# A change to a kernel

A Trainium2 kernel in raw Bass. Each change is traced through the code before it is run; then its result is given, and at the end why.

## The inputs

From the reference program:

~~~python
kernel_name = 'mk_seq_postln_d1_jaxref_r4_a4bc7a'
~~~

The reference program's inputs, by name, type and shape:

~~~text
L0_attn_x: float32 [8, 2048, 256]
L0_attn_W_in: float32 [256, 1024]
L0_attn_conv_w: float32 [512, 1, 4]
L0_attn_conv_b: float32 [512]
L0_attn_W_xproj: float32 [512, 33]
L0_attn_A_log: float32 [512, 16]
L0_attn_D: float32 [512]
L0_attn_W_out: float32 [512, 256]
L0_ffn_w_gate: float32 [704, 256]
L0_ffn_w_up: float32 [704, 256]
L0_ffn_w_down: float32 [256, 704]
~~~

## The kernel

This version passes the check below. Parts that the changes do not touch are left out, as marked.

~~~python
from contextlib import ExitStack
import concourse.bass as bass
from concourse import mybir
ALU = mybir.AluOpType
ACT = mybir.ActivationFunctionType
AX_X = mybir.AxisListType.X
F32 = mybir.dt.float32
F32R = mybir.dt.float32r
BF16 = mybir.dt.bfloat16
I32 = mybir.dt.int32
P = 128
TPS = 4
ST = TPS * P
EPS = 1e-5
QB = 16
TWO22 = 4194304.0
TIE = 1.0 - 2.0 ** -24
HALF_STEP = 1.5 * TWO22
NO_SIGN = 0x7FFFFFFF
def at_least(eng, sem, value):
    if isinstance(value, int) and value <= 0:
        return
    eng.wait_ge(sem, value)
def capped(value, top):
    return min(value, top) if isinstance(value, int) else value
def block_kernel(nc, x, W_in, conv_w, conv_b, W_xproj, D_skip, W_out, w_gate, w_up, w_down, out):
    B, L, DM = x.shape
    DI = W_in.shape[1] // 2
    NS = (W_xproj.shape[1] - 1) // 2
    NX = W_xproj.shape[1]
    KC = conv_w.shape[2]
    FF = w_gate.shape[0]
    KM = DM // P
    NB = DI // P
    SPS = L // ST
    NSUP = B * SPS
    NT = NSUP * TPS
    FC = FF // P
    FR = FF - FC * P
    H3 = 3 * NS
    QX = DM // QB
    QH = FF // QB
    assert NB == TPS and SPS == TPS and KM == 2 and KC == 4 and FR == 64 and FC == 5
    xf = x.rearrange("b (s t p) d -> (b s) p t d", t=TPS, p=P)
    xtile = x.rearrange("b (n p) d -> (b n) p d", p=P)
    of = out.rearrange("b (n p) d -> (b n) p d", p=P)
    with ExitStack() as ctx:
        def sb(name, shape, dt=F32):
            return ctx.enter_context(nc.sbuf_tensor(name, shape, dt))
        def sem(name):
            return ctx.enter_context(nc.semaphore(name))
# ... lines 52 to 54 left out
        wgu_lo = sb("wgu_lo", [P, KM, 2 * FF], F32R)
        wd_hi = sb("wd_hi", [P, FC + 1, DM], F32R)
        wd_lo = sb("wd_lo", [P, FC + 1, DM], F32R)
        wout = sb("wout", [P, NB, DM])
        wxp = sb("wxp", [P, NB, NX])
        cw = sb("cw", [P, NB, KC])
        cb = sb("cb", [P, NB])
        dsk = sb("dsk", [P, NB])
        ident = sb("ident", [P, P])
        nhalf = sb("nhalf", [P, 1])
        warm = sb("warm", [P, 1])
        szr = sb("szr", [P, NB, SPS, ST])
        xcr = sb("xcr", [P, NB, SPS, ST])
        ctr = sb("ctr", [H3, SPS, ST], F32R)
        r1 = sb("r1", [P, TPS, DM])
        xin = sb("xin", [P, TPS, DM])
        xt_hi = sb("xt_hi", [P, KM, ST], F32R)
        xt_lo = sb("xt_lo", [P, KM, ST], F32R)
        xps = sb("xps", [P, KC - 1 + ST])
        hist = sb("hist", [P, NB, KC - 1])
        acc = sb("acc", [P, ST])
        xcs = sb("xcs", [P, 2, ST])
        xct = sb("xct", [P, TPS, DI])
        ssm = sb("ssm", [P, TPS, NX])
        sp = sb("sp", [P, 3, TPS])
        delta = sb("delta", [P, TPS])
        dB = sb("dB", [P, TPS, H3])
        ccat = sb("ccat", [P, TPS, H3])
        hacc = sb("hacc", [H3, DI])
        hcat = sb("hcat", [H3, DI], F32R)
        g = sb("g", [P, 2, NB, ST])
        xres = sb("xres", [P, 2, DM])
        st1 = sb("st1", [P, 6])
        mv1 = sb("mv1", [P, 2])
        rs1 = sb("rs1", [P, 1])
        nm1 = sb("nm1", [P, 1])
        xv = sb("xv", [P, DM])
        xbig = sb("xbig", [P, DM])
        xnq = sb("xnq", [P, DM], BF16)
        xqs = sb("xqs", [P, DM])
        xqT = sb("xqT", [P, 2 * KM, P], F32R)
        qsx = sb("qsx", [P, 3, QX])
        hbuf = sb("hbuf", [P, FF + (FC + 1) * P])
        hnq = sb("hnq", [P, FF], BF16)
        hqT = sb("hqT", [P, 2 * (FC + 1), P], F32R)
        qsh = sb("qsh", [P, 3, QH])
        r2 = sb("r2", [P, DM])
        st2 = sb("st2", [P, 6])
        mv2 = sb("mv2", [P, 2])
        rs2 = sb("rs2", [P, 1])
        nm2 = sb("nm2", [P, 1])
        outb = sb("outb", [P, 2, DM])
        pgu = ctx.enter_context(nc.psum_tensor("pgu", [P, 3 * 512], F32))
        pa = ctx.enter_context(nc.psum_tensor("pa", [P, 512], F32))
        pb = ctx.enter_context(nc.psum_tensor("pb", [P, 512], F32))
        pc = ctx.enter_context(nc.psum_tensor("pc", [P, 512], F32))
        pd = ctx.enter_context(nc.psum_tensor("pd", [P, 512], F32))
        pe_ = ctx.enter_context(nc.psum_tensor("pe_", [P, 512], F32))
# ... lines 113 to 115 left out
        id_ready = sem("id_ready")
        wq_link = sem("wq_link")
        wq_ready = sem("wq_ready")
        wt_pe = sem("wt_pe")
        wt_hi = sem("wt_hi")
        wt_lo = sem("wt_lo")
        win_h = sem("win_h")
        win_l = sem("win_l")
        xin_landed = sem("xin_landed")
        xt_pe = sem("xt_pe")
        xt_h = sem("xt_h")
        xt_l = sem("xt_l")
        xp_pe = sem("xp_pe")
        xp_copied = sem("xp_copied")
        hist_set = sem("hist_set")
        tap_done = sem("tap_done")
        conv = sem("conv")
        xc_ready = sem("xc_ready")
        xc_saved = [sem("xc_saved0"), sem("xc_saved1")]
        xct_pe = sem("xct_pe")
        xct_copied = sem("xct_copied")
        ssm_pe = sem("ssm_pe")
        ssm_added = sem("ssm_added")
        z_pe = sem("z_pe")
        z_ready = sem("z_ready")
        sp_link = sem("sp_link")
        d_ready = sem("d_ready")
        dB_ready = sem("dB_ready")
        cc_hi = sem("cc_hi")
        cc_ready = sem("cc_ready")
        h_pe = sem("h_pe")
# ... lines 147 to 162 left out
        r1_ready = sem("r1_ready")
        xq_link = sem("xq_link")
        xbig_ready = sem("xbig_ready")
        xprod_done = sem("xprod_done")
        xq_pe = sem("xq_pe")
        xqT_hi = sem("xqT_hi")
        xqT_lo = sem("xqT_lo")
        gu_pe = sem("gu_pe")
        sg_ready = sem("sg_ready")
        h_done = sem("h_done")
        hq_link = sem("hq_link")
# ... lines 174 to 187 left out
        NWEIGHTS = 11
        flat_sz = szr[:, :, :, :].rearrange("p a b c -> p (a b c)")
        flat_xc = xcr[:, :, :, :].rearrange("p a b c -> p (a b c)")
        GW = (FC + 1) * DM
# ... lines 192 to 198 left out
        wsmall = g[:, 0, 0, :]
        def blocks(ap):
            return ap.rearrange("p (n k) -> p n k", k=QB)
        def spread(ap):
            return ap.unsqueeze(2).broadcast_to([P, ap.shape[1], QB])
        def walk(body, fori, last=1):
# ... lines 205 to 218 left out
        def wait_apart(eng, *waits):
            waits = [(sm, v if isinstance(v, int) else eng.to_reg(v)) for sm, v in waits
                     if not (isinstance(v, int) and v <= 0)]
            eng.wait_ge(id_ready, 2)
            for sm, v in waits:
                eng.wait_ge(sm, v)
        def exists(number, top=NT):
            return not isinstance(number, int) or 0 <= number < top
        def ring_place(s, j):
            if j > 0:
                return j - 1, s
            return NB - 1, ((s + SPS - 1) % SPS if isinstance(s, int) else s - 1)
        def late_y(j, s):
            return j == 0 and isinstance(s, int) and s == 0
        def tail_here(j, s, sg):
            return exists(sg - 1, NSUP) and j == (0 if late_y(0, s) else 1)
        block = ctx.enter_context(nc.Block())
        @block.sync
        def _(q):
# ... lines 238 to 247 left out
            q.dma_start(wxp[:, :, :], W_xproj.rearrange("(c p) n -> p c n", p=P)).then_inc(w_landed, 16)
            q.dma_start(cw[:, :, :], conv_w.rearrange("(c p) a k -> p c (a k)", p=P)).then_inc(w_landed, 16)
            with nc.allow_non_contiguous_dma(reason="512 values, once"):
                q.dma_start(cb[:, :], conv_b.rearrange("(c p) -> p c", p=P)).then_inc(w_landed, 16)
                q.dma_start(dsk[:, :], D_skip.rearrange("(c p) -> p c", p=P)).then_inc(w_landed, 16)
            q.dma_start(xin[:, :, :], xf[0]).then_inc(xin_landed, 16)
            def body(i, sg, b, s):
                for j in range(TPS):
                    u, w = 4 * sg + j, 4 * i + j
                    v, to, tz = u - 1, w - 4, w - 8
                    if exists(to + 1):
                        at_least(q, r_done, to)
                        q.dma_start(xres[:, (j + 1) % 2, :], xtile[to + 1])\
                            .then_inc(xres_landed[(j + 1) % 2], 16)
                    if j == 1 and exists(sg, NSUP) and not (isinstance(sg, int) and sg == NSUP - 1):
                        q.wait_ge(xt_pe, 2 * sg + 2)
                        q.dma_start(xin[:, :, :], xf[sg + 1]).then_inc(xin_landed, 16)
                    if exists(v):
                        jb, sb_ = ring_place(s, j)
                        wait_apart(q, (xc_ready, v + 1), (yd_done, w))
                        q.dma_start(xcr[:, jb, sb_, :], xcs[:, jb % 2, :]).then_inc(xc_saved[jb % 2], 16)
                    if exists(tz):
# ... lines 270 to 275 left out
        def _(pool):
            pool.memset(ident[:, :], 0.0).then_inc(id_zero, 1)
            pool.wait_ge(id_zero, 1)
            pool.affine_select(out=ident[:, :], in_=ident[:, :], compare_op=ALU.not_equal, fill=1.0,
                               base=0, pattern=[[-1, P]], channel_multiplier=1).then_inc(id_ready, 1)
            pool.memset(nhalf[:, :], -0.5).then_inc(id_ready, 1)
            pool.wait_ge(w_landed, 16 * NWEIGHTS)
            pool.wait_ge(win_h, 1)
            pool.tensor_tensor(win_lo[:, :, :].rearrange("p k n -> p (k n)"), raw_in,
                               win_hi[:, :, :].rearrange("p k n -> p (k n)"), ALU.subtract)\
                .then_inc(win_l, 1)
            def gate(i, j, s, w):
                pool.wait_ge(yd_done, w + 1)
                pool.wait_ge(z_ready, w + 1)
                pool.tensor_tensor(g[:, s % 2, j, :], g[:, s % 2, j, :], szr[:, j, s, :], ALU.mult)\
                    .then_inc(g_ready, 1)
            def body(i, sg, b, s):
                for j in range(TPS):
                    u, w = 4 * sg + j, 4 * i + j
                    v, to, tx, tg, td, tz = u - 1, w - 4, w - 5, w - 6, w - 7, w - 8
                    p1, p2 = exists(sg, NSUP), exists(i, NSUP)
                    if p2 and not late_y(j, s):
                        gate(i, j, s, w)
                    if exists(tx):
                        pool.wait_ge(xq_link, 6 * tx + 6)
                        at_least(pool, xq_pe, tx)
                        pool.tensor_tensor(blocks(xqs[:, :]), blocks(xnq[:, :]), spread(qsx[:, 1, :]),
                                           ALU.mult).then_inc(xprod_done, 1)
                    if j == 0 and exists(v):
                        st = sg - 1
                        wait_apart(pool, (ssm_added, 4 * st + 4), (ct_pe, st))
                        c_in = ssm[:, :, 1 + NS:NX]
                        c2 = ccat[:, :, :].rearrange("p t (a n) -> p t a n", a=3)
                        pool.tensor_copy(c2[:, :, 0, :].bitcast(F32R), c_in)
                        pool.tensor_copy(c2[:, :, 2, :].bitcast(F32R), c_in).then_inc(cc_hi, 1)
                        pool.wait_ge(cc_hi, st + 1)
                        pool.tensor_tensor(c2[:, :, 1, :].bitcast(F32R), c_in, c2[:, :, 0, :], ALU.subtract)\
                            .then_inc(cc_ready, 1)
                    if exists(to):
                        wait_apart(pool, (mv1_done, to + 1), (r1_ready, to))
                        pool.tensor_scalar(rs1[:, :], mv1[:, 1:2], EPS, None, ALU.add).then_inc(rs1_eps, 1)
                        pool.wait_ge(rs1_eps, to + 1)
                        pool.tensor_tensor(rs1[:, :], rs1[:, :], nhalf[:, :], ALU.pow).then_inc(rs1_done, 1)
                        wait_apart(pool, (rs1_done, to + 1))
                        pool.tensor_scalar(nm1[:, :], mv1[:, 0:1], rs1[:, :], -1.0, ALU.mult, ALU.mult)\
                            .then_inc(nm1_done, 1)
                    if p1:
                        wait_apart(pool, (conv, 3 * u))
                        if isinstance(s, int) and s == 0:
                            pool.memset(xps[:, 0:KC - 1], 0.0).then_inc(hist_set, 1)
                        else:
                            pool.tensor_copy(xps[:, 0:KC - 1], hist[:, j, :]).then_inc(hist_set, 1)
                        wait_apart(pool, (hist_set, u + 1), (xp_copied, u + 1), (xc_ready, u))
                        pool.tensor_copy(hist[:, j, :], xps[:, ST:ST + KC - 1])
                        pool.tensor_scalar(acc[:, :], xps[:, KC - 1:KC - 1 + ST], cw[:, j, KC - 1:KC],
                                           cb[:, j:j + 1], ALU.mult, ALU.add).then_inc(tap_done, 1)
                    if exists(tg):
                        pool.wait_ge(hq_link, 6 * tg + 6)
                        pool.tensor_tensor(blocks(hbuf[:, FF:2 * FF]), blocks(hnq[:, :]),
                                           spread(qsh[:, 1, :]), ALU.mult).then_inc(hprod_done, 1)
                    if exists(td):
                        wait_apart(pool, (mv2_done, td + 1), (out_ready, td))
                        pool.tensor_scalar(rs2[:, :], mv2[:, 1:2], EPS, None, ALU.add).then_inc(rs2_eps, 1)
                        pool.wait_ge(rs2_eps, td + 1)
                        pool.tensor_tensor(rs2[:, :], rs2[:, :], nhalf[:, :], ALU.pow).then_inc(rs2_done, 1)
                        wait_apart(pool, (rs2_done, td + 1))
                        pool.tensor_scalar(nm2[:, :], mv2[:, 0:1], rs2[:, :], -1.0, ALU.mult, ALU.mult)\
                            .then_inc(nm2_done, 1)
                    if p2 and late_y(j, s):
                        gate(i, j, s, w)
            walk(body, pool.Fori)
        def weight_groups():
            groups = []
            for n, base in ((0, 0), (1, FF)):
                for k in range(KM):
                    rows = [(c, P if c < FC else FR) for c in range(FC + 1)]
                    for part in (rows[0:4], rows[4:]):
                        pieces = [(quant_w[n][0:m, c * DM + k * P:c * DM + (k + 1) * P], m)
                                  for c, m in part]
                        width = sum(m for _, m in part)
                        lo = base + part[0][0] * P
                        groups.append((P, pieces, wgu_hi[:, k, lo:lo + width], wgu_lo[:, k, lo:lo + width]))
            for c in range(FC + 1):
                m = P if c < FC else FR
                pieces = [(quant_w[2][:, h * FF + c * P:h * FF + c * P + m], P) for h in range(KM)]
                groups.append((m, pieces, wd_hi[0:m, c, :], wd_lo[0:m, c, :]))
            return groups
        W_GROUPS = weight_groups()
        W_NEEDS = [1] * 4 + [2] * 4 + [3] * (FC + 1)
        @block.tensor
        def _(pe):
            pe.wait_ge(id_ready, 2)
            for n, (rows, pieces, _, _) in enumerate(W_GROUPS):
# ... lines 369 to 372 left out
                for src, m in pieces:
                    mm = pe.transpose(bank[0:rows, at:at + m], src, ident[0:src.shape[0], 0:src.shape[0]])
                    at += m
                mm.then_inc(wt_pe, 1)
            pe.wait_ge(wt_lo, len(W_GROUPS))
            pe.wait_ge(win_l, 1)
            pe.wait_ge(w_landed, 16 * NWEIGHTS)
            def split_product(bank, n, pairs):
                for m, (lhsT, rhs) in enumerate(pairs):
                    mm = pe.matmul(bank, lhsT, rhs, start=(m == 0), stop=(m == len(pairs) - 1))
                return mm
            def y_product(j, s, b, i, w, ssm_before):
                wait_apart(pe, (h_ready, b + 1), (ct_ready, i + 1), (yd_done, w), (ssm_added, ssm_before))
                pe.matmul(pc[:, :], hcat[:, j * P:(j + 1) * P], ctr[:, s, :], start=True, stop=True)\
                    .then_inc(y_pe, 1)
            def projection(bank, cols):
                return split_product(bank, ST, [(win_hi[:, k, cols], xt_hi[:, k, :]) for k in range(KM)]
                                     + [(win_hi[:, k, cols], xt_lo[:, k, :]) for k in range(KM)]
                                     + [(win_lo[:, k, cols], xt_hi[:, k, :]) for k in range(KM)])
            def z_product(j, s, u, sg):
                at_least(pe, z_ready, u)
                if j == 0:
                    pe.wait_ge(xt_l, 2 * sg + 2)
                projection(pb[:, :], slice(DI + j * P, DI + (j + 1) * P)).then_inc(z_pe, 1)
            def partial_state(sg, y_before):
                pe.wait_ge(dB_ready, sg)
                pe.wait_ge(xct_copied, 4 * sg)
                pe.wait_ge(ssm_added, 4 * sg)
                at_least(pe, yd_done, y_before)
                for t in range(TPS):
                    mm = pe.matmul(pc[0:H3, :], dB[:, t, :], xct[:, t, :],
                                   start=(t == 0), stop=(t == TPS - 1))
                mm.then_inc(h_pe, 1)
            def transposed_c(sg, xp_before, xct_before):
                wait_apart(pe, (cc_ready, sg), (xp_copied, xp_before), (xct_copied, xct_before))
                for t in range(TPS):
                    mm = pe.transpose(pa[0:H3, t * P:(t + 1) * P], ccat[:, t, :], ident[:, :])
                mm.then_inc(ct_pe, 1)
            def output_projection(i, j, s, to, td):
                pe.wait_ge(g_ready, 4 * i)
                at_least(pe, hqT_hi, 2 * td + 2)
                at_least(pe, hqT_lo, 2 * td + 2)
                at_least(pe, r_done, to)
                for c in range(NB):
                    mm = pe.matmul(pd[:, 0:DM], g[:, (s + 1) % 2, c, j * P:(j + 1) * P],
                                   wout[:, c, :], start=(c == 0), stop=(c == NB - 1))
                mm.then_inc(o_pe, 1)
            def transposed_x(td, tx):
                pe.wait_ge(xprod_done, tx + 1)
                at_least(pe, hqT_hi, 2 * td + 1)
                at_least(pe, hqT_lo, 2 * td + 1)
                at_least(pe, xqT_lo, tx)
                for c in range(KM):
                    mm = pe.transpose(pe_[:, c * P:(c + 1) * P], xqs[:, c * P:(c + 1) * P], ident[:, :])
                mm.then_inc(xq_pe, 1)
            def transposed_conv(j, jb, sg, u, v, p1):
                pe.wait_ge(xc_ready, v + 1)
                if p1:
                    pe.wait_ge(xp_copied, u + 1)
                if j == 1:
                    at_least(pe, ct_ready, sg)
                for t in range(TPS):
                    mm = pe.transpose(pa[:, t * P:(t + 1) * P], xcs[:, jb % 2, t * P:(t + 1) * P],
                                      ident[:, :])
                mm.then_inc(xct_pe, 1)
            def state_projection(j, jb, s, sg, v, w):
                pe.wait_ge(xc_ready, v + 1)
                at_least(pe, yd_done, w if late_y(j, s) else w + 1)
                at_least(pe, ssm_added, v)
                if j == 1:
                    at_least(pe, h_added, sg)
                for t in range(TPS):
                    mm = pe.matmul(pc[:, t * NX:(t + 1) * NX], xcs[:, jb % 2, t * P:(t + 1) * P],
                                   wxp[:, jb, :], start=True, stop=True)
                mm.then_inc(ssm_pe, 1)
            def down_projection(to, td):
                pe.wait_ge(hqT_hi, 2 * td + 2)
                pe.wait_ge(hqT_lo, 2 * td + 2)
                pe.wait_ge(r_done, capped(to + 1, NT))
                pairs = []
                for c in range(FC + 1):
                    m_ = P if c < FC else FR
                    pairs += [(hqT[0:m_, c, :], wd_hi[0:m_, c, :]),
                              (hqT[0:m_, c, :], wd_lo[0:m_, c, :]),
                              (hqT[0:m_, FC + 1 + c, :], wd_hi[0:m_, c, :])]
                split_product(pd[:, 0:DM], DM, pairs).then_inc(dn_pe, 1)
            def body(i, sg, b, s):
                for j in range(TPS):
# ... lines 461 to 464 left out
                    if j == 0 and p1:
# ... lines 466 to 468 left out
                        for k in range(KM):
                            for t in range(TPS):
                                mm = pe.transpose((pa, pb)[k][:, t * P:(t + 1) * P],
                                                  xin[:, t, k * P:(k + 1) * P], ident[:, :])
                            mm.then_inc(xt_pe, 1)
                    if p2 and not late_y(j, s):
                        y_product(j, s, b, i, w, capped(v, NT))
                    if exists(tg):
# ... lines 477 to 479 left out
                        for lo in range(0, 2 * FF, 512):
# ... lines 481 to 484 left out
                            mm = split_product(pgu[:, lo:hi_], hi_ - lo, pairs)
                        mm.then_inc(gu_pe, 1)
                    if exists(td):
                        pe.wait_ge(hprod_done, td + 1)
                        at_least(pe, xqT_hi, capped(tx, NT))
                        at_least(pe, xqT_lo, capped(tx, NT))
                        for n in range(4):
                            mm = pe.transpose(pe_[:, n * P:(n + 1) * P],
                                              hbuf[:, FF + n * P:FF + (n + 1) * P], ident[:, :])
                        mm.then_inc(hq_pe, 1)
                        at_least(pe, r_done, capped(to, NT))
                        at_least(pe, r2_done, td)
                        for n in range(4, FC + 1):
                            mm = pe.transpose(pd[:, (n - 4) * P:(n - 3) * P],
                                              hbuf[:, FF + n * P:FF + (n + 1) * P], ident[:, :])
                        mm.then_inc(hq_pe, 1)
                    if p1:
                        if j == 0:
# ... lines 503 to 505 left out
                        if j == 1 and late_y(0, s):
                            at_least(pe, ct_ready, sg)
                        projection(pa[:, :], slice(j * P, (j + 1) * P)).then_inc(xp_pe, 1)
                    if not late_y(j, s) and p1:
                        z_product(j, s, u, sg)
# ... lines 511 to 535 left out
        def _(act):
            act.wait_ge(w_landed, 16 * NWEIGHTS)
            act.activation(win_hi[:, :, :].rearrange("p k n -> p (k n)"), raw_in, ACT.Copy).then_inc(win_h, 1)
            for n, (rows, pieces, hi, _) in enumerate(W_GROUPS):
                act.wait_ge(wt_pe, n + 1)
                act.activation(hi, (pa, pb)[n % 2][0:rows, 0:hi.shape[1]], ACT.Copy).then_inc(wt_hi, 1)
            def silu_table():
                act.activation(warm[:, :], ident[:, 0:1], ACT.Silu)
            def silu_z(i, j, s, u, w):
                act.wait_ge(z_pe, u + 1)
                if exists(i, NSUP):
                    act.wait_ge(g_ready, w + 1)
                act.activation(szr[:, j, s, :], pb[:, :], ACT.Silu).then_inc(z_ready, 1)
            def xc_copy(j, jb, v):
                act.wait_ge(xct_pe, v + 1)
                act.activation(xct[:, :, jb * P:(jb + 1) * P],
                               pa[:, :].rearrange("p (t n) -> p t n", t=TPS), ACT.Copy)\
                    .then_inc(xct_copied, 1)
            def c_copy(j, s, sg):
                act.wait_ge(ct_pe, sg)
                act.activation(ctr[:, ring_place(s, 0)[1], :], pa[0:H3, :], ACT.Copy).then_inc(ct_ready, 1)
            def softplus(sg):
                st = sg - 1
                act.wait_ge(ssm_added, 4 * st + 4)
                at_least(act, d_ready, st)
                act.activation(sp[:, 0, :], ssm[:, :, 0], ACT.Abs).then_inc(sp_link, 1)
                act.wait_ge(sp_link, 3 * st + 1)
                act.activation(sp[:, 1, :], sp[:, 0, :], ACT.Exp, scale=-1.0).then_inc(sp_link, 1)
                act.wait_ge(sp_link, 3 * st + 2)
                act.activation(sp[:, 2, :], sp[:, 1, :], ACT.Ln, bias=1.0).then_inc(sp_link, 1)
            def body(i, sg, b, s):
                for j in range(TPS):
                    u, w = 4 * sg + j, 4 * i + j
                    v, to, tx, tg, td, tz = u - 1, w - 4, w - 5, w - 6, w - 7, w - 8
                    p1 = exists(sg, NSUP)
                    jb = (j - 1) % NB
                    if j == 0 and p1:
                        for k in range(KM):
                            act.wait_ge(xt_pe, 2 * sg + k + 1)
                            act.activation(xt_hi[:, k, :], (pa, pb)[k][:, :], ACT.Copy).then_inc(xt_h, 1)
                    if exists(td):
                        act.wait_ge(hq_pe, 2 * td + 1)
                        act.activation(hqT[:, 0:4, :], pe_[:, :].rearrange("p (c n) -> p c n", c=4), ACT.Copy)\
                            .then_inc(hqT_hi, 1)
                        act.wait_ge(hq_pe, 2 * td + 2)
                        act.activation(hqT[:, 4:6, :], pd[:, 0:2 * P].rearrange("p (c n) -> p c n", c=2),
                                       ACT.Copy).then_inc(hqT_hi, 1)
                    if exists(tg):
                        act.wait_ge(gu_pe, tg + 1)
                        at_least(act, hq_link, 6 * tg)
                        act.activation(hbuf[:, 0:FF], pgu[:, 0:FF], ACT.Silu).then_inc(sg_ready, 1)
                    if exists(tx):
                        act.wait_ge(xq_link, 6 * tx + 4)
                        act.activation(xbig[:, :], xv[:, :], ACT.Abs, scale=TWO22).then_inc(xbig_ready, 1)
                    if exists(v):
                        act.wait_ge(conv, 3 * v + 3)
                        at_least(act, ssm_pe, v - 1)
                        at_least(act, xc_saved[jb % 2], 16 * (2 * (sg - (1 if j == 0 else 0)) + jb // 2))
                        act.activation(xcs[:, jb % 2, :], acc[:, :], ACT.Silu).then_inc(xc_ready, 1)
                    if p1:
                        act.wait_ge(xp_pe, u + 1)
                        at_least(act, conv, 3 * u)
                        at_least(act, tap_done, u)
                        act.activation(xps[:, KC - 1:KC - 1 + ST], pa[:, :], ACT.Copy).then_inc(xp_copied, 1)
                    if not late_y(j, s) and p1:
                        silu_z(i, j, s, u, w)
                    if exists(tx):
                        act.wait_ge(xq_pe, tx + 1)
                        act.activation(xqT[:, 0:KM, :], pe_[:, 0:DM].rearrange("p (c n) -> p c n", c=KM), ACT.Copy)\
                            .then_inc(xqT_hi, 1)
                    if exists(tz):
                        act.wait_ge(nm2_done, tz + 1)
                        at_least(act, out_saved[j % 2], 16 * (2 * i + j // 2 - 4))
                        act.activation(outb[:, j % 2, :], r2[:, :], ACT.Identity, bias=nm2[:, :],
                                       scale=rs2[:, :]).then_inc(out_ready, 1)
                    if j != 1 and exists(v):
                        xc_copy(j, jb, v)
                    if j == 0 and exists(v) and late_y(j, s):
                        softplus(sg)
                    if exists(tg):
                        act.wait_ge(hq_link, 6 * tg + 4)
                        act.activation(hbuf[:, 0:FF], hbuf[:, FF:2 * FF], ACT.Abs, scale=TWO22)\
                            .then_inc(hbig_ready, 1)
                    if j == 1 and tail_here(j, s, sg):
# ... lines 620 to 622 left out
                    if j == 0 and tail_here(j, s, sg):
                        c_copy(j, s, sg)
                    if late_y(j, s) and p1:
                        silu_z(i, j, s, u, w)
                    if exists(to):
                        act.wait_ge(nm1_done, to + 1)
                        act.activation(r1[:, j, :], r1[:, j, :], ACT.Identity, bias=nm1[:, :], scale=rs1[:, :])\
                            .then_inc(r1_ready, 1)
                    if j == 0 and exists(v) and not late_y(j, s):
# ... lines 632 to 635 left out
        def _(dve):
            def q_absmax(src, small):
                return dve.tensor_reduce(small[0], blocks(src), AX_X, ALU.max, apply_absolute_value=True)
            def q_scale(small):
                return dve.tensor_scalar(small[1], small[0], 1.0 / 6.0, 1e-12, ALU.mult, ALU.max)
            def q_inverse(small):
                return dve.reciprocal(small[2], small[1])
            def q_divide(src, small, v):
                return dve.scalar_tensor_tensor(blocks(v), blocks(src), -TIE, spread(small[2]),
                                                ALU.mult, ALU.mult)
            def q_add(v, big):
                return dve.scalar_tensor_tensor(v, big, HALF_STEP, v, ALU.max, ALU.add)
            def q_take(v, big, q):
                return dve.scalar_tensor_tensor(q, big, HALF_STEP, v, ALU.max, ALU.subtract)
            dve.memset(raw_g[FR:P, FC * DM:GW], 0.0)
            dve.memset(raw_u[FR:P, FC * DM:GW], 0.0).then_inc(w_zero, 1)
            dve.memset(hacc[:, :], 0.0).then_inc(w_zero, 1)
            dve.memset(hbuf[:, 2 * FF:FF + (FC + 1) * P], 0.0).then_inc(w_zero, 1)
# ... lines 654 to 656 left out
            def wlink(ins):
                count[0] += 1
                ins.then_inc(wq_link, 1)
                dve.wait_ge(wq_link, count[0])
# ... lines 661 to 680 left out
            def y_skip(i, j, s, w):
                dve.wait_ge(y_pe, w + 1)
                dve.wait_ge(xc_saved[j % 2], 16 * (2 * i + j // 2 + 1))
                at_least(dve, o_pe, 4 * i - 4)
                dve.scalar_tensor_tensor(g[:, s % 2, j, :], xcr[:, j, s, :], dsk[:, j:j + 1], pc[:, :],
                                         ALU.mult, ALU.add).then_inc(yd_done, 1)
            def delta_b(sg):
                st = sg - 1
                dve.wait_ge(sp_link, 3 * st + 3)
                dve.scalar_tensor_tensor(delta[:, :], ssm[:, :, 0], 0.0, sp[:, 2, :],
                                         ALU.max, ALU.add).then_inc(d_ready, 1)
                dve.wait_ge(d_ready, st + 1)
                at_least(dve, h_pe, st)
                dve.tensor_tensor(
                    dB[:, :, :].rearrange("p t (a n) -> p t a n", a=3),
                    ssm[:, :, 1:1 + NS].unsqueeze(2).broadcast_to([P, TPS, 3, NS]),
                    delta[:, :].unsqueeze(2).unsqueeze(3).broadcast_to([P, TPS, 3, NS]),
                    ALU.mult).then_inc(dB_ready, 1)
            def add_state(sg, s, b):
                st = sg - 1
                dve.wait_ge(h_pe, st + 1)
                at_least(dve, h_added, st)
                dve.tensor_tensor(hacc[:, :], hacc[:, :], pc[0:H3, :], ALU.add).then_inc(h_added, 1)
                if isinstance(s, int) and s == 0:
                    dve.wait_ge(h_added, st + 1)
                    dve.tensor_scalar(hcat[:, :], hacc[:, :], 1.0 / L, None, ALU.mult)\
                        .then_inc(h_link, 1)
                    dve.wait_ge(h_link, 2 * b + 1)
                    dve.scalar_tensor_tensor(hcat[2 * NS:H3, :], hacc[2 * NS:H3, :], 1.0 / L,
                                             hcat[2 * NS:H3, :], ALU.mult, ALU.subtract)\
                        .then_inc(h_link, 1)
                    dve.wait_ge(h_link, 2 * b + 2)
                    dve.memset(hacc[:, :], 0.0).then_inc(h_ready, 1)
                    dve.wait_ge(h_ready, b + 1)
            def add_projection(j, v, sg):
                dve.wait_ge(ssm_pe, v + 1)
                view = pc[:, 0:TPS * NX].rearrange("p (t n) -> p t n", t=TPS)
                if j == 1:
                    at_least(dve, dB_ready, sg)
                    at_least(dve, cc_ready, sg)
                    dve.tensor_copy(ssm[:, :, :], view).then_inc(ssm_added, 1)
                else:
                    dve.wait_ge(ssm_added, v)
                    dve.tensor_tensor(ssm[:, :, :], ssm[:, :, :], view, ALU.add).then_inc(ssm_added, 1)
            def body(i, sg, b, s):
                for j in range(TPS):
                    u, w = 4 * sg + j, 4 * i + j
                    v, to, tx, tg, td, tz = u - 1, w - 4, w - 5, w - 6, w - 7, w - 8
                    p1, p2 = exists(sg, NSUP), exists(i, NSUP)
                    jb = (j - 1) % NB
                    h = hbuf[:, FF:2 * FF]
                    def tap(k):
                        if not exists(v):
                            return
                        if k == 0:
                            dve.wait_ge(tap_done, v + 1)
                        else:
                            dve.wait_ge(conv, 3 * v + k)
                        dve.scalar_tensor_tensor(acc[:, :], xps[:, k:k + ST], cw[:, jb, k:k + 1], acc[:, :],
                                                 ALU.mult, ALU.add).then_inc(conv, 1)
                    if j == 0 and p1:
                        for k in range(KM):
                            dve.wait_ge(xt_h, 2 * sg + k + 1)
                            dve.tensor_tensor(xt_lo[:, k, :], (pa, pb)[k][:, :], xt_hi[:, k, :],
                                              ALU.subtract).then_inc(xt_l, 1)
                    if p2 and not late_y(j, s):
                        y_skip(i, j, s, w)
                    tap(0)
                    if exists(tx):
                        wait_apart(dve, (r1_ready, tx + 1))
                        q_absmax(r1[:, (j - 1) % TPS, :], small_x).then_inc(xq_link, 1)
                    tap(1)
                    if exists(tx):
                        at_least(dve, xprod_done, tx)
                        dve.wait_ge(xq_link, 6 * tx + 1)
                        q_scale(small_x).then_inc(xq_link, 1)
                    if exists(tx):
                        dve.wait_ge(xq_link, 6 * tx + 2)
                        q_inverse(small_x).then_inc(xq_link, 1)
                    tap(2)
                    if exists(tx):
                        dve.wait_ge(xq_link, 6 * tx + 3)
                        q_divide(r1[:, (j - 1) % TPS, :], small_x, xv[:, :]).then_inc(xq_link, 1)
                    if exists(td):
                        dve.wait_ge(hqT_hi, 2 * td + 1)
                        dve.tensor_tensor(hqT[:, FC + 1:FC + 5, :], pe_[:, :].rearrange("p (c n) -> p c n", c=4),
                                          hqT[:, 0:4, :], ALU.subtract).then_inc(hqT_lo, 1)
                        dve.wait_ge(hqT_hi, 2 * td + 2)
                        dve.tensor_tensor(hqT[:, FC + 5:FC + 7, :],
                                          pd[:, 0:2 * P].rearrange("p (c n) -> p c n", c=2),
                                          hqT[:, 4:6, :], ALU.subtract).then_inc(hqT_lo, 1)
                    if exists(tx):
                        dve.wait_ge(xbig_ready, tx + 1)
                        q_add(xv[:, :], xbig[:, :]).then_inc(xq_link, 1)
                        dve.wait_ge(xq_link, 6 * tx + 5)
                        q_take(xv[:, :], xbig[:, :], xnq[:, :]).then_inc(xq_link, 1)
                    if j == 1 and tail_here(j, s, sg):
                        delta_b(sg)
                    if exists(tg):
                        dve.wait_ge(sg_ready, tg + 1)
                        at_least(dve, hq_pe, 2 * tg)
                        dve.tensor_tensor(h, hbuf[:, 0:FF], pgu[:, FF:2 * FF], ALU.mult).then_inc(h_done, 1)
                    if j != 1 and exists(v):
                        add_projection(j, v, sg)
                    if exists(tg):
                        dve.wait_ge(h_done, tg + 1)
                        q_absmax(h, small_h).then_inc(hq_link, 1)
                    if exists(tg):
                        at_least(dve, hprod_done, tg)
                        dve.wait_ge(hq_link, 6 * tg + 1)
                        q_scale(small_h).then_inc(hq_link, 1)
                    if exists(tg):
                        dve.wait_ge(hq_link, 6 * tg + 2)
                        q_inverse(small_h).then_inc(hq_link, 1)
                    if exists(tg):
                        dve.wait_ge(hq_link, 6 * tg + 3)
                        q_divide(h, small_h, h).then_inc(hq_link, 1)
                    if exists(to):
                        dve.wait_ge(o_pe, to + 1)
                        dve.wait_ge(xres_landed[j % 2], 16 * (2 * i + j // 2 - 1))
                        dve.tensor_tensor(r1[:, j, :], pd[:, 0:DM], xres[:, j % 2, :], ALU.add)\
                            .then_inc(r_done, 1)
                    if exists(to):
                        wait_apart(dve, (r_done, to + 1))
                        dve.bn_stats(st1[:, :], r1[:, j, :]).then_inc(st1_done, 1)
                    if exists(tx):
                        dve.wait_ge(xqT_hi, tx + 1)
                        dve.tensor_tensor(xqT[:, KM:2 * KM, :], pe_[:, 0:DM].rearrange("p (c n) -> p c n", c=KM),
                                          xqT[:, 0:KM, :], ALU.subtract).then_inc(xqT_lo, 1)
                    if exists(to):
                        wait_apart(dve, (st1_done, to + 1), (r1_ready, to))
                        dve.bn_aggr(mv1[:, :], st1[:, :]).then_inc(mv1_done, 1)
                    if exists(tg):
                        dve.wait_ge(hbig_ready, tg + 1)
                        q_add(h, hbuf[:, 0:FF]).then_inc(hq_link, 1)
                        dve.wait_ge(hq_link, 6 * tg + 5)
                        q_take(h, hbuf[:, 0:FF], hnq[:, :]).then_inc(hq_link, 1)
                    if j == 1 and tail_here(j, s, sg):
                        add_state(sg, s, b)
# ... lines 820 to 837 left out
_INS = ['L0_attn_x', 'L0_attn_W_in', 'L0_attn_conv_w', 'L0_attn_conv_b', 'L0_attn_W_xproj', 'L0_attn_D',
        'L0_attn_W_out', 'L0_ffn_w_gate', 'L0_ffn_w_up', 'L0_ffn_w_down']
def kernel(**inputs):
# ... lines 841 to 846 left out
    for name in _INS:
        a = _np.ascontiguousarray(inputs[name])
        arrays[f"in_{name}_dram"] = a
        args.append(nc.dram_tensor(f"in_{name}_dram", a.shape, _mybir.dt.from_np(a.dtype), kind="ExternalInput").ap())
    shape = inputs['L0_attn_x'].shape
    args.append(nc.dram_tensor("out_0_dram", shape, _mybir.dt.float32, kind="ExternalOutput").ap())
# ... lines 853 to 856 left out
~~~

## The check

Each version is built for the chip and then run in the instruction-level simulator with its race detector on. The run must end, and the outputs must be finite and agree with the reference within bounds. A version can fail by a data race, a semaphore race, a deadlock, NaN or inf, wrong values, a read of memory that it has not written, or a refusal by the build. The simulator fills memory that was never written with NaN and refuses most reads of bytes that still belong to an earlier tile. The race detector takes semaphore waits and drains, with what follows from them, as order. Queue order serves between TensorE's matmuls and transposes, except in the row-tile case below; on another engine it does not order a compute instruction's write after an earlier compute instruction's read, whatever the distance. It also counts as data races, when nothing orders them, two engines on one PSUM bank and 32-partition quadrant, reads included; two matmuls from different row tiles of one tiling mode into one bank and quadrant; and two Pool instructions in which different Q7 cores both read or both write the same 16 partitions, the cores being counted from each operand's start partition. A wait on an engine's compute instruction covers its earlier compute instructions. Most reads of SBUF or PSUM bytes last written under another tensor's name are refused, padding included.

## Change 1, to the kernel above

~~~diff
--- before.py
+++ after.py
@@ -73,6 +73,7 @@
         xps = sb("xps", [P, KC - 1 + ST])
         hist = sb("hist", [P, NB, KC - 1])
         acc = sb("acc", [P, ST])
+        tap0 = sb("tap0", [P, ST])
         xcs = sb("xcs", [P, 2, ST])
         xct = sb("xct", [P, TPS, DI])
         ssm = sb("ssm", [P, TPS, NX])
@@ -91,7 +92,6 @@
         xv = sb("xv", [P, DM])
         xbig = sb("xbig", [P, DM])
         xnq = sb("xnq", [P, DM], BF16)
-        xqs = sb("xqs", [P, DM])
         xqT = sb("xqT", [P, 2 * KM, P], F32R)
         qsx = sb("qsx", [P, 3, QX])
         hbuf = sb("hbuf", [P, FF + (FC + 1) * P])
@@ -128,6 +128,7 @@
         xp_pe = sem("xp_pe")
         xp_copied = sem("xp_copied")
         hist_set = sem("hist_set")
+        first_tap = sem("first_tap")
         tap_done = sem("tap_done")
         conv = sem("conv")
         xc_ready = sem("xc_ready")
@@ -296,10 +297,16 @@
                     p1, p2 = exists(sg, NSUP), exists(i, NSUP)
                     if p2 and not late_y(j, s):
                         gate(i, j, s, w)
+                    if p1:
+                        wait_apart(pool, (conv, 2 * u))
+                        if isinstance(s, int) and s == 0:
+                            pool.memset(xps[:, 0:KC - 1], 0.0).then_inc(hist_set, 1)
+                        else:
+                            pool.tensor_copy(xps[:, 0:KC - 1], hist[:, j, :]).then_inc(hist_set, 1)
                     if exists(tx):
                         pool.wait_ge(xq_link, 6 * tx + 6)
                         at_least(pool, xq_pe, tx)
-                        pool.tensor_tensor(blocks(xqs[:, :]), blocks(xnq[:, :]), spread(qsx[:, 1, :]),
+                        pool.tensor_tensor(blocks(xv[:, :]), blocks(xnq[:, :]), spread(qsx[:, 1, :]),
                                            ALU.mult).then_inc(xprod_done, 1)
                     if j == 0 and exists(v):
                         st = sg - 1
@@ -320,15 +327,10 @@
                         pool.tensor_scalar(nm1[:, :], mv1[:, 0:1], rs1[:, :], -1.0, ALU.mult, ALU.mult)\
                             .then_inc(nm1_done, 1)
                     if p1:
-                        wait_apart(pool, (conv, 3 * u))
-                        if isinstance(s, int) and s == 0:
-                            pool.memset(xps[:, 0:KC - 1], 0.0).then_inc(hist_set, 1)
-                        else:
-                            pool.tensor_copy(xps[:, 0:KC - 1], hist[:, j, :]).then_inc(hist_set, 1)
-                        wait_apart(pool, (hist_set, u + 1), (xp_copied, u + 1), (xc_ready, u))
+                        wait_apart(pool, (xp_copied, u + 1))
                         pool.tensor_copy(hist[:, j, :], xps[:, ST:ST + KC - 1])
-                        pool.tensor_scalar(acc[:, :], xps[:, KC - 1:KC - 1 + ST], cw[:, j, KC - 1:KC],
-                                           cb[:, j:j + 1], ALU.mult, ALU.add).then_inc(tap_done, 1)
+                        wait_apart(pool, (first_tap, u + 1))
+                        pool.tensor_tensor(acc[:, :], acc[:, :], tap0[:, :], ALU.add).then_inc(tap_done, 1)
                     if exists(tg):
                         pool.wait_ge(hq_link, 6 * tg + 6)
                         pool.tensor_tensor(blocks(hbuf[:, FF:2 * FF]), blocks(hnq[:, :]),
@@ -423,7 +425,7 @@
                 at_least(pe, hqT_lo, 2 * td + 1)
                 at_least(pe, xqT_lo, tx)
                 for c in range(KM):
-                    mm = pe.transpose(pe_[:, c * P:(c + 1) * P], xqs[:, c * P:(c + 1) * P], ident[:, :])
+                    mm = pe.transpose(pe_[:, c * P:(c + 1) * P], xv[:, c * P:(c + 1) * P], ident[:, :])
                 mm.then_inc(xq_pe, 1)
             def transposed_conv(j, jb, sg, u, v, p1):
                 pe.wait_ge(xc_ready, v + 1)
@@ -588,17 +590,25 @@
                         act.wait_ge(xq_link, 6 * tx + 4)
                         act.activation(xbig[:, :], xv[:, :], ACT.Abs, scale=TWO22).then_inc(xbig_ready, 1)
                     if exists(v):
-                        act.wait_ge(conv, 3 * v + 3)
+                        act.wait_ge(conv, 2 * v + 2)
                         at_least(act, ssm_pe, v - 1)
                         at_least(act, xc_saved[jb % 2], 16 * (2 * (sg - (1 if j == 0 else 0)) + jb // 2))
                         act.activation(xcs[:, jb % 2, :], acc[:, :], ACT.Silu).then_inc(xc_ready, 1)
                     if p1:
                         act.wait_ge(xp_pe, u + 1)
-                        at_least(act, conv, 3 * u)
+                        at_least(act, conv, 2 * u)
                         at_least(act, tap_done, u)
-                        act.activation(xps[:, KC - 1:KC - 1 + ST], pa[:, :], ACT.Copy).then_inc(xp_copied, 1)
+                        act.activation(xps[:, KC - 1:KC - 1 + ST], pa[:, :], ACT.Copy)
+                        at_least(act, xc_ready, u)
+                        act.activation(acc[:, :], pa[:, :], ACT.Identity, bias=cb[:, j:j + 1],
+                                       scale=cw[:, j, KC - 1:KC]).then_inc(xp_copied, 1)
                     if not late_y(j, s) and p1:
                         silu_z(i, j, s, u, w)
+                    if p1:
+                        act.wait_ge(xp_copied, u + 1)
+                        act.wait_ge(hist_set, u + 1)
+                        act.activation(tap0[:, :], xps[:, 0:ST], ACT.Copy, scale=cw[:, j, 0:1])\
+                            .then_inc(first_tap, 1)
                     if exists(tx):
                         act.wait_ge(xq_pe, tx + 1)
                         act.activation(xqT[:, 0:KM, :], pe_[:, 0:DM].rearrange("p (c n) -> p c n", c=KM), ACT.Copy)\
@@ -732,10 +742,10 @@
                     def tap(k):
                         if not exists(v):
                             return
-                        if k == 0:
+                        if k == 1:
                             dve.wait_ge(tap_done, v + 1)
                         else:
-                            dve.wait_ge(conv, 3 * v + k)
+                            dve.wait_ge(conv, 2 * v + 1)
                         dve.scalar_tensor_tensor(acc[:, :], xps[:, k:k + ST], cw[:, jb, k:k + 1], acc[:, :],
                                                  ALU.mult, ALU.add).then_inc(conv, 1)
                     if j == 0 and p1:
@@ -745,7 +755,6 @@
                                               ALU.subtract).then_inc(xt_l, 1)
                     if p2 and not late_y(j, s):
                         y_skip(i, j, s, w)
-                    tap(0)
                     if exists(tx):
                         wait_apart(dve, (r1_ready, tx + 1))
                         q_absmax(r1[:, (j - 1) % TPS, :], small_x).then_inc(xq_link, 1)
@@ -754,37 +763,39 @@
                         at_least(dve, xprod_done, tx)
                         dve.wait_ge(xq_link, 6 * tx + 1)
                         q_scale(small_x).then_inc(xq_link, 1)
+                    tap(2)
                     if exists(tx):
                         dve.wait_ge(xq_link, 6 * tx + 2)
                         q_inverse(small_x).then_inc(xq_link, 1)
-                    tap(2)
-                    if exists(tx):
+                        at_least(dve, xq_pe, tx)
                         dve.wait_ge(xq_link, 6 * tx + 3)
                         q_divide(r1[:, (j - 1) % TPS, :], small_x, xv[:, :]).then_inc(xq_link, 1)
                     if exists(td):
                         dve.wait_ge(hqT_hi, 2 * td + 1)
                         dve.tensor_tensor(hqT[:, FC + 1:FC + 5, :], pe_[:, :].rearrange("p (c n) -> p c n", c=4),
                                           hqT[:, 0:4, :], ALU.subtract).then_inc(hqT_lo, 1)
+                    if exists(tx):
+                        dve.wait_ge(xbig_ready, tx + 1)
+                        q_add(xv[:, :], xbig[:, :]).then_inc(xq_link, 1)
+                    if exists(td):
                         dve.wait_ge(hqT_hi, 2 * td + 2)
                         dve.tensor_tensor(hqT[:, FC + 5:FC + 7, :],
                                           pd[:, 0:2 * P].rearrange("p (c n) -> p c n", c=2),
                                           hqT[:, 4:6, :], ALU.subtract).then_inc(hqT_lo, 1)
-                    if exists(tx):
-                        dve.wait_ge(xbig_ready, tx + 1)
-                        q_add(xv[:, :], xbig[:, :]).then_inc(xq_link, 1)
-                        dve.wait_ge(xq_link, 6 * tx + 5)
-                        q_take(xv[:, :], xbig[:, :], xnq[:, :]).then_inc(xq_link, 1)
                     if j == 1 and tail_here(j, s, sg):
                         delta_b(sg)
                     if exists(tg):
                         dve.wait_ge(sg_ready, tg + 1)
                         at_least(dve, hq_pe, 2 * tg)
                         dve.tensor_tensor(h, hbuf[:, 0:FF], pgu[:, FF:2 * FF], ALU.mult).then_inc(h_done, 1)
+                    if exists(tx):
+                        dve.wait_ge(xq_link, 6 * tx + 5)
+                        q_take(xv[:, :], xbig[:, :], xnq[:, :]).then_inc(xq_link, 1)
+                    if exists(tg):
+                        dve.wait_ge(h_done, tg + 1)
+                        q_absmax(h, small_h).then_inc(hq_link, 1)
                     if j != 1 and exists(v):
                         add_projection(j, v, sg)
-                    if exists(tg):
-                        dve.wait_ge(h_done, tg + 1)
-                        q_absmax(h, small_h).then_inc(hq_link, 1)
                     if exists(tg):
                         at_least(dve, hprod_done, tg)
                         dve.wait_ge(hq_link, 6 * tg + 1)
~~~

### Trace

1. Diff, hunk by hunk.
- `tap0` [P, ST] F32 is added and `xqs` is removed; `first_tap` is a new semaphore.
- Pool: the write of `xps[:, 0:3]` moves up to just after `gate`, with wait `(conv, 2 * u)`.
- Pool: the product of `xnq` and `qsx` now goes to `xv`.
- Pool: the old tap block loses `conv`, `hist_set` and `xc_ready`; it waits on `xp_copied`, saves `hist`, waits on `first_tap` and adds `tap0` into `acc`.
- PE: `transposed_x` reads `xv`.
- ACT: conv counts become 2 per unit; ACT writes `acc` with bias and scale, then `tap0`.
- DVE: `tap(0)` is gone, `tap(1)` waits on `tap_done`, and `tap(2)` on `conv` 2v+1. `q_divide` gains a wait on `xq_pe`. `q_add`, `q_take`, `q_absmax` on h and `add_projection` are reordered.

2. Space and operands. Growth is 2048 - 1024 = 1024 bytes per partition. The total cannot be formed because allocations are left out. `tap0` is written by ACT before Pool reads it (`first_tap` u+1). ACT reading PSUM `pa` into SBUF `acc` is legal, as are its [P,1] bias `cb` and scale `cw`, loaded before `w_landed`. The Pool add touches SBUF only, so the Trainium skill's PSUM page, which bars GpSimd from PSUM, is kept.

3. Values of the convolution. ACT gives cw3·x + cb in `acc`. `tap0` is `xps[:, 0:ST]` times `cw[:, j, 0:1]`, and Pool adds it. DVE adds k=1 and k=2 with `jb`, which is the channel block of v. All four taps are present; only the rounding differs.

4. `conv` counts. Unit v raises it from 2v to 2v+2. For v=0, tap(1) waits on `tap_done` 1, tap(2) on `conv` 1, and ACT's Silu on `conv` 2. Pool at u=1 waits on `conv` 2. At u=0 that wait is dropped, being 0. For a middle unit u=9, Pool waits on 18, reached by v=8. The last v makes 2·NT. No printed 3-per-unit count remains.

5. `acc` hazards. Can ACT overwrite `acc` while its own Silu still reads it? `at_least(act, xc_ready, u)` orders that, Silu of v=u-1 being the u-th increment. DVE taps of u-1 are ordered by `conv` 2u. Pool's update waits for `xp_copied` u+1, carried by the `acc` write.

6. `xps` hazards. Pool writes columns 0..2 after `conv` 2u. DVE's reads for u-1 are then done. ACT's `tap0` read for u-1 is done too, since tap(1) waited on `tap_done` u, whose add waited on `first_tap` u. ACT overwrites columns 3 and up after `tap_done` u, which covers Pool's earlier history copy from `xps`. Pool's next copy waits on `xp_copied`, whose instruction follows the `xps` write. ACT's `tap0` waits on both halves. `tap0` itself is rewritten only after `tap_done` u.

7. `xv` hazards. Pool writes it after `xq_link` 6tx+6, so `q_take` has read it. ACT's Abs read was covered by `xbig_ready` before `q_add`. PE waits on `xprod_done`, and the next `q_divide` waits on `xq_pe` tx. These orders hold.

8. `hist` hazards. The removed block carried `(hist_set, u + 1)`. What else needed it? In unit u with s not 0, Pool does `pool.tensor_copy(xps[:, 0:KC - 1], hist[:, j, :])`, a read of `hist[:, j]`. Later in the same unit it does `pool.tensor_copy(hist[:, j, :], xps[:, ST:ST + KC - 1])`, a write of the same bytes. Under the check, Pool queue order does not order a write after an earlier read. Some wait must cover the first copy.

9. Candidates by unit. The semaphore counts imply sg = i + 4 once i is 0 or more: `szr[:, j, s]` is written for sg and read for i in the same s, and `ring_place` has four slots. With `to = w - 4` present, `pool.wait_ge(rs1_eps, to + 1)` is a wait on a Pool instruction issued after the read, which covers it. At j=0 with v present, `pool.wait_ge(cc_hi, st + 1)` does likewise.

10. Unit sg=1, j=1: u=5, i=-4, w=-15. None of `to`, `tx`, `tg`, `td` or p2 exists, and j is not 0. Pool runs: waits `id_ready` 2 and `conv` 10; copies `hist[:, 1]` into `xps`, raising `hist_set` to 6; waits `id_ready` 2 and `xp_copied` 6; writes `hist[:, 1]`. `id_ready` was met long ago. No self wait lies between.

11. Does `xp_copied` 6 come round through the read? ACT raises it after waits on `xp_pe` 6, `conv` 10, `tap_done` 5 and `xc_ready` 5. ACT's `act.wait_ge(hist_set, u + 1)` stands after this instruction, with `tap0`. `tap_done` 5 belongs to u=4, before the read. DVE's taps for v=4 also rest on `tap_done` 5. PE's printed projection for j=1 has only a `late_y` wait, false for s=1; part of PE's loop head (461 to 464) is left out and is not guessed at. `first_tap` 6 would cover the read through `hist_set`, but Pool waits on it after the `hist` write. No printed path orders the pair.

12. Can the absence of DVE's old `tap(0)` or the moved DVE work deadlock? Pool's top wait `conv` 2u needs tap(2) of u-1, which needs `xprod_done` tx and `r1_ready` tx+1, both from the previous trip. ACT's `tap0` needs the history write of this trip, placed early on Pool. `q_take` now follows `sg_ready`, which ACT raises before it reaches `xq_pe`. No cycle appears in printed lines.

13. Weighing. Arithmetic, counts and the `xv` reuse hold. The write of `hist[:, j]` after the read of `hist[:, j]` on Pool has no wait between them in the early units where s is not 0 and j is 1, 2 or 3. It depends on no schedule, because the order is missing from the graph. The forecast is a data race on `hist`.

Verdict before the run: it fails with a data race (chance of passing: 12 in 100).

### Result

The version failed with a data race.

~~~text
RaceCondition: Single-core race (core 0)
WRITE(hist) without proper synchronization with prior op READ(hist) which is Pool instruction #28, but this WRITE is only synchronized with Pool instructions through #27.
Prior Instruction I-1005 :  PL TensorCopy wait:S[conv]>=10 out=[dt.float32@xps_set:[[515, 128], [1, 3]]] in=[dt.float32@hist_set+3:[[12, 128], [1, 3]]]  update:S[hist_set]++1
Current Instruction I-1008 :  PL TensorCopy wait:S[xp_copied]>=6 out=[dt.float32@hist_set+3:[[12, 128], [1, 3]]] in=[dt.float32@xps_set+512:[[515, 128], [1, 3]]] 
~~~

## Trying a fix

Steps 8 to 11 found this: I-1005 is Pool's read of `hist[:, 1]` at u=5 and I-1008 its overwrite, with `conv` 10 and `xp_copied` 6. The write needs `hist_set` 6 first; waiting there, in the existing wait, keeps the new tap split.

~~~diff
--- before.py
+++ after.py
@@ -328,5 +328,5 @@
                             .then_inc(nm1_done, 1)
                     if p1:
-                        wait_apart(pool, (xp_copied, u + 1))
+                        wait_apart(pool, (hist_set, u + 1), (xp_copied, u + 1))
                         pool.tensor_copy(hist[:, j, :], xps[:, ST:ST + KC - 1])
                         wait_apart(pool, (first_tap, u + 1))
~~~

The wait on `hist_set` u+1 is met by the `xps` copy already issued in the same unit, so it puts the `hist` write after that read and adds no cycle. Its count holds for the memset too. The orders of `acc`, `xps`, `tap0` and `xv` appear closed. Left-out lines, the space total and changed rounding before quantisation remain the risks, all smaller than the fault that is cured. Chance of passing: 87 in 100.

The patched version passed the check.

The run confirms that the restored wait closes the reported race in the simulator and that it hid no second fault; the patched version was not run on a chip. The patch cures the fault and keeps the rest of the change. It gives up only the freedom of Pool's two history copies to overlap. In units where `rs1_eps` or `cc_hi` already covers the read, the wait adds nothing needed. No other printed place needs the same mending.

## Why change 1 failed

The rule that decides the case is the check's own: outside TensorE, queue order does not order a compute instruction's write after an earlier compute instruction's read, whatever the distance. Before the change, `(hist_set, u + 1)` in the same `wait_apart` call protected the write of `hist[:, j, :]`.

On a chip harm is unlikely (not run). Both operands start at partition 0, so each Q7 core touches only its own 16 partitions. The Trainium skill's GPSIMD page says that a core starts the next instruction as soon as it finishes its share, and places the hazard where a different core wrote.

The trace in hindsight. The forecast was right. Steps 8, 10 and 11 decided it, and they hold. Step 9 rightly exempts j=0 once v exists, where `pool.wait_ge(cc_hi, st + 1)` stands between the copies, and later trips, where the wait on `rs1_eps` does. Steps 9 and 10 rest on the unseen `walk` for i, and step 11 on PE lines left out; the message settles the missing order. The patched version, which adds only the restored wait, bears out the closed doubts on `xv`, `acc`, `tap0` and deadlock, for the simulator only.

To carry over. When a block on an engine other than TensorE is split and its waits are shared out, list each dropped wait, including one on a semaphore that the engine raises itself. Then look for a write that follows a read of the same bytes with no wait left that orders the two, above all in the first trips, where optional blocks with other self-waits are absent.
